# A change to a kernel

A Trainium2 kernel in raw Bass. Each change is traced through the code before it is run; then its result is given, and at the end why.

## The inputs

The reference program's inputs, by name, type and shape:

~~~text
x: float32 [32, 128, 128]
cond_1024: float32 [32, 128]
L0_cond_weight: float32 [128, 128]
L0_attn_W_qkv: float32 [128, 3072]
L0_attn_W_out: float32 [1024, 128]
L0_cond2_W_f: float32 [128, 128]
L0_cond2_b_f: float32 [128]
L0_cond2_W_i: float32 [128, 128]
L0_cond2_b_i: float32 [128]
L0_cond2_W_h: float32 [128, 128]
L0_cond2_b_h: float32 [128]
L0_ffn_cn_w1: float32 [128, 128]
L0_ffn_cn_b1: float32 [128]
L0_ffn_cn_w2: float32 [128, 64]
L0_ffn_cn_b2: float32 [64]
L0_ffn_cn_w3: float32 [64, 32]
L0_ffn_cn_b3: float32 [32]
L0_ffn_cn_w4: float32 [32, 1]
L0_ffn_cn_b4: float32 [1]
L0_ffn_gc_w1: float32 [128, 64]
L0_ffn_gc_b1: float32 [64]
L0_ffn_gc_w2: float32 [64, 32]
L0_ffn_gc_b2: float32 [32]
L0_ffn_gc_w3: float32 [32, 1]
L0_ffn_gc_b3: float32 [1]
L0_ffn_adaptive_range: float32 [1]
L1_cond_gate_w: float32 [384, 4]
L1_cond_gate_b: float32 [4]
L1_cond_time_w: float32 [128, 8]
L1_cond_time_b: float32 [8]
L1_cond_ew1: float32 [4, 128, 512]
L1_cond_eb1: float32 [4, 512]
L1_cond_ew2: float32 [4, 512, 128]
L1_cond_eb2: float32 [4, 128]
L1_cond_sw1: float32 [128, 512]
L1_cond_sb1: float32 [512]
L1_cond_sw2: float32 [512, 128]
L1_cond_sb2: float32 [128]
L1_attn_Wq: float32 [128, 128]
L1_attn_bq: float32 [128]
L1_attn_Wk: float32 [128, 128]
L1_attn_bk: float32 [128]
L1_attn_Wv: float32 [128, 128]
L1_attn_bv: float32 [128]
L1_attn_gamma: float32 [128]
L1_attn_beta: float32 [128]
L1_cond2_base_layer: float32 [128, 128]
L1_cond2_w1: float32 [128, 128]
L1_cond2_b1: float32 [128]
L1_cond2_w2: float32 [128, 2048]
L1_cond2_b2: float32 [2048]
L1_cond2_ln_g: float32 [128]
L1_cond2_ln_b: float32 [128]
L1_ffn_slot_init: float32 [64, 128]
L1_ffn_w1: float32 [256, 64]
L1_ffn_b1: float32 [64]
L1_ffn_w2: float32 [64, 64]
L1_ffn_b2: float32 [64]
L1_ffn_tau: float32 [1]
L1_ffn_Wih: float32 [384, 128]
L1_ffn_Whh: float32 [384, 128]
L1_ffn_bih: float32 [384]
L1_ffn_bhh: float32 [384]
L1_ffn_wq: float32 [128, 32]
L1_ffn_bq: float32 [32]
L1_ffn_wk: float32 [128, 32]
L1_ffn_bk: float32 [32]
L1_ffn_wv: float32 [128, 128]
L1_ffn_bv: float32 [128]
L1_ffn_ln_g: float32 [128]
L1_ffn_ln_b: float32 [128]
L1_ffn_wvp: float32 [128, 128]
L1_ffn_bvp: float32 [128]
L1_ffn_wo: float32 [128, 128]
L1_ffn_bo: float32 [128]
~~~

## The kernel

This version passes the check below. Parts that the changes do not touch are left out, as marked.

~~~python
from contextlib import ExitStack
import numpy as np
import concourse.bass as bass
from concourse import mybir
F32 = mybir.dt.float32
F32R = mybir.dt.float32r
BF16 = mybir.dt.bfloat16
ALU = mybir.AluOpType
ACTF = mybir.ActivationFunctionType
AX = mybir.AxisListType
B, T, D = 32, 128, 128
N = B * T
NEG = -1e30
COLS = [
    ("wqT", 1024), ("wkT", 1024), ("w0", 128), ("wvT", 1024), ("wout", 1024),
    ("condT", 32), ("ident", 128), ("mask", 128),
    ("wfT", 128), ("wiT", 128), ("whT", 128), ("bf", 1), ("bi", 1), ("bh", 1),
    ("cw1", 128), ("cw2", 64), ("cw3", 64), ("cw4", 256), ("cb1", 1), ("cb2", 1), ("cb3", 1), ("cb4", 1),
    ("gw1", 64), ("gw2", 32), ("gw3", 128), ("gb1", 1), ("gb2", 1), ("gb3", 1), ("ar", 1), ("twist", 128),
    ("gatew", 12), ("gateb", 4), ("timew", 8), ("timeb", 8), ("lower", 16),
    ("ew1", 2048), ("eb1", 16), ("ew2", 2048), ("eb2", 4), ("sw1", 512), ("sb1", 4), ("sw2", 512), ("sb2", 1),
    ("aq", 128), ("bq", 1), ("ak", 128), ("bk", 1), ("av", 128), ("bv", 128), ("gamma", 1), ("beta", 1),
# ... lines 23 to 33 left out
WIDE = _at
FIRST = OFF["condT"][0]
class Queue:
    def __init__(self, eng, new_sem, name):
        self.eng, self.new_sem, self.name = eng, new_sem, name
        self.seen = {}
        self.stage("s0")
    def stage(self, label):
        self.sem = self.new_sem(f"{self.name}_{label}")
        self.n = 0
    def wait(self, toks):
        need = {}
        todo = list(toks)
        while todo:
            t = todo.pop()
            if t is None:
                continue
            if isinstance(t, list):
                todo += t
                continue
            s, v = t
            if v > need.get(id(s), (s, 0))[1]:
                need[id(s)] = (s, v)
        for k, (s, v) in need.items():
            if self.seen.get(k, 0) < v:
                self.eng.wait_ge(s, v)
                self.seen[k] = v
    def do(self, make, *toks, inc=True):
        self.wait(toks)
        ins = make(self.eng)
        if not inc:
            return None
        self.n += 1
        ins.then_inc(self.sem, 1)
        return (self.sem, self.n)
    def last(self):
        return (self.sem, self.n) if self.n else None
def build(nc, xT_d, w_d, out_d):
    ctx = ExitStack()
    with ctx:
        def sb(name, shape, dt=F32):
            return ctx.enter_context(nc.sbuf_tensor(name, shape, dt))
        def new_sem(name):
            return ctx.enter_context(nc.semaphore(name))
        PB = [ctx.enter_context(nc.psum_tensor(f"PB{i}", [128, 512], F32)) for i in range(8)]
        W = sb("W", [128, WIDE - FIRST])
        XF = sb("XF", [128, N])
        HF = sb("HF", [128, N])
        XT = sb("XT", [128, N])
# ... lines 83 to 85 left out
        W1 = scope.enter_context(nc.sbuf_tensor("W1", [128, FIRST], F32))
        def w(name, rows=128, a=0, b=None):
            o, c = OFF[name]
            b = c if b is None else b
            if o < FIRST:
                return W1[0:rows, o + a:o + b]
            return W[0:rows, o - FIRST + a:o - FIRST + b]
        used = [0]
        def sm(cols):
            a = used[0]
            used[0] += cols
            assert used[0] <= 1600
            return small[:, a:a + cols]
        area = {}
        def scratch(label, cols, rcols=0):
            area["AR"] = scope.enter_context(nc.sbuf_tensor(f"AR_{label}", [128, cols], F32))
            area["RR"] = scope.enter_context(nc.sbuf_tensor(f"RR_{label}", [128, rcols], F32R)) if rcols else None
            area["a"], area["r"], area["cols"], area["rcols"] = 0, 0, cols, rcols
        def ar(cols):
            a = area["a"]
            area["a"] += cols
            assert area["a"] <= area["cols"], area
            return area["AR"][:, a:a + cols]
        def rr(cols):
            a = area["r"]
            area["r"] += cols
            assert area["r"] <= area["rcols"], area
            return area["RR"][:, a:a + cols]
# ... lines 114 to 123 left out
        def load_x(i):
            nc.sync.dma_start(XF[:, i * 1024:(i + 1) * 1024], xT_d[:, i * 1024:(i + 1) * 1024]).then_inc(s_x[i], 16)
# ... lines 126 to 132 left out
        LQ, LC, LV, LW = [(s, 16) for s in s_w]
        LX = [(s, 16) for s in s_x]
        def barrier(label, cols, rcols=0, more=()):
            toks = [e.last() for e in engines] + list(more)
            for e in engines:
                e.stage(label)
                e.wait(toks)
            scope.close()
            scratch(label, cols, rcols)
        CH = 8
        def cs(tile, c, n=512):
            return tile[:, c * n:(c + 1) * n]
        def v4(ap):
            return ap.rearrange("p (b t) -> p b t", b=4)
        ident = w("ident")
        scratch("s1", 1664, 15360)
        GS = scope.enter_context(nc.sbuf_tensor("GS", [128, 1536], F32))
# ... lines 150 to 156 left out
        AH, AL_ = rr(2048), rr(2048)
        BH, BL = rr(2048), rr(2048)
# ... lines 159 to 177 left out
        t2 = dve.do(lambda e: e.tensor_tensor(ys2, ysT, ysT, ALU.mult), t_ys)
# ... lines 179 to 183 left out
        NCH = 16
        xs, uf = ar(256), ar(256)
        UH, UL = [rr(256) for _ in range(2)], [rr(256) for _ in range(2)]
        KH = [rr(1024).rearrange("p (h b j) -> p h b j", h=4, b=2) for _ in range(3)]
        KL = [rr(1024).rearrange("p (h b j) -> p h b j", h=4, b=2) for _ in range(3)]
        VP = [cs(XT, i) for i in range(8)] + [ar(512) for _ in range(2)]
        wvo_raw = w("wvT", 128, 0, 512), w("wvT", 128, 512, 1024), w("wout", 128, 0, 512)
        SS = [W1[:, i * 512:(i + 1) * 512] for i in range(4)] + [wvo_raw[0]]
        PT = list(wvo_raw[1:])
        mx = [sm(4) for _ in range(5)]
        rc = [sm(4) for _ in range(5)]
        FG, IG, SM = GS[:, 0:512], GS[:, 512:1024], GS[:, 1024:1536]
        pj_free = {5: None, 6: t5, 7: None}
        pj_n = [0]
        def pj():
            k = 5 + pj_n[0] % 3
            pj_n[0] += 1
            return PB[k], k
# ... lines 202 to 205 left out
        def pair3(bank_ap, lh, ll, rh, rl, toks, inc=True):
            pe.do(lambda e: e.matmul(bank_ap, lh, rh, start=True, stop=False), toks, inc=False)
            pe.do(lambda e: e.matmul(bank_ap, ll, rh, start=False, stop=False), inc=False)
            return pe.do(lambda e: e.matmul(bank_ap, lh, rl, start=False, stop=True), inc=inc)
        def scaled(c):
            x3 = XF[:, c * 256:(c + 1) * 256].rearrange("p (b t) -> p b t", b=2)
            ta = pool.do(lambda e: e.tensor_tensor(xs.rearrange("p (b t) -> p b t", b=2), x3,
                                                   ysT[:, 2 * c:2 * c + 2].unsqueeze(2).broadcast_to([128, 2, 128]), ALU.mult),
                         LX[c // 4], t_ys, xs_r[0])
            xs_tok[c] = ta
        def proj_u(c):
            i = c % 2
            ta = xs_tok[c]
            bank, k = pj()
            xs_r[0] = tb = pe.do(lambda e: e.matmul(bank[:, 0:256], w("w0"), xs, start=True, stop=True), ta, pj_free[k], LQ)
            pj_free[k] = tu = dve.do(lambda e: e.tensor_tensor(uf.rearrange("p (b t) -> p b t", b=2),
                                                               bank[:, 0:256].rearrange("p (b t) -> p b t", b=2),
                                                               dT[:, 2 * c:2 * c + 2].unsqueeze(2).broadcast_to([128, 2, 128]), ALU.mult),
                                     tb, t_d, uf_r[0])
            th = act.do(lambda e: e.activation(UH[i], uf, ACTF.Copy), tu, u_readers.get(c - 2))
            uf_r[0] = tl = dve.do(lambda e: e.tensor_tensor(UL[i], uf, UH[i], ALU.subtract), th, u_readers.get(c - 2))
            tok_u[c] = [th, tl]
        def proj_v(u):
            c, g, b = units[u]
            i = c % 2
            bank, k = pj()
            sl, bl = slice(g * 512, (g + 1) * 512), slice(b * 128, (b + 1) * 128)
            u_readers[c] = tp = pair3(bank[:, :], UH[i][:, bl], UL[i][:, bl], BH[:, sl], BL[:, sl], [tok_u[c], t_B, pj_free[k]])
            pj_free[k] = tok_v[u] = act.do(lambda e: e.activation(VP[u % 10], bank[:, :], ACTF.Copy), tp, k_pv.get(u - 10))
# ... lines 235 to 249 left out
        U = len(units)
# ... lines 251 to 265 left out
        def a_E(u):
            r = u % 5
            for h in range(4):
                hl = slice(h * 128, (h + 1) * 128)
                k_exp[u] = act.do(lambda e: e.activation(SS[r][:, hl], SS[r][:, hl], ACTF.Exp, bias=mx[r][:, h:h + 1], scale=-1.0,
                                                         accum_out=rc[r][:, h:h + 1]), k_max[(u, h)], k_nrm.get(u - 5))
        def a_N(u):
            r = u % 5
            s3 = SS[r].rearrange("p (h j) -> p h j", h=4)
            t = dve.do(lambda e: e.reciprocal(rc[r], rc[r]), k_exp[u])
            k_nrm[u] = pool.do(lambda e: e.tensor_tensor(s3, s3, rc[r].unsqueeze(2).broadcast_to([128, 4, 128]), ALU.mult), t)
        def a_T(u):
            bank, r = PB[4], u % 5
            for h in range(4):
                t = pe.do(lambda e: e.transpose(bank[:, h * 128:(h + 1) * 128], SS[r][:, h * 128:(h + 1) * 128], ident),
                          k_nrm[u], k_cp.get(u - 1), LC, inc=h == 3)
            k_T[u] = t
            k_cp[u] = act.do(lambda e: e.activation(PT[u % 2], bank[:, :], ACTF.Copy), t, k_pv.get(u - 2))
        def a_PV(u):
            c, g, b = units[u]
            for h in range(4):
                hl = slice(h * 128, (h + 1) * 128)
                t = pe.do(lambda e: e.matmul(PB[2 + b][:, 0:128], VP[u % 10][:, hl], PT[u % 2][:, hl], start=(g, h) == (0, 0), stop=(g, h) == (3, 3)),
                          k_cp[u], tok_v[u], y_free.get((c - 1, b)), inc=h == 3)
            k_pv[u] = t
            if g == 3:
                q = slice((2 * c + b) * 128, (2 * c + b + 1) * 128)
                y_free[(c, b)] = dve.do(lambda e: e.tensor_tensor(XF[:, q], PB[2 + b][:, 0:128], XF[:, q], ALU.add), t, xs_tok[c])
                tok_x[c] = [y_free.get((c, 0)), y_free.get((c, 1))]
# ... lines 295 to 297 left out
            def project(wn):
                bank, k = pj()
                return bank, k, pe.do(lambda e: e.matmul(bank[:, :], w(wn), cs(XF, c), start=True, stop=True),
                                      tok_x[2 * c], tok_x[2 * c + 1], LW, pj_free[k])
# ... lines 302 to 387 left out
        t7 = dve.do(lambda e: e.tensor_scalar(ar07, w("ar"), 0.7, None, ALU.mult))
# ... lines 389 to 417 left out
        for _ in rec:
# ... lines 419 to 423 left out
        HR = later.enter_context(nc.sbuf_tensor("HR", [128, 4096], F32, side="right"))
        EH1, EL1, EH2, EL2 = rr(2048), rr(2048), rr(2048), rr(2048)
        SH1, SL1, SH2, SL2 = rr(512), rr(512), rr(512), rr(512)
        XH, XL = [rr(512) for _ in range(3)], [rr(512) for _ in range(3)]
        HH = [rr(512) for _ in range(5)]
        HL = [rr(512) for _ in range(5)]
        ar03, b4h2 = sm(1), sm(1)
        th2 = dve.do(lambda e: e.tensor_scalar(b4h2, w("cb4"), 0.5, None, ALU.mult))
        t3_ = dve.do(lambda e: e.tensor_scalar(ar03, w("ar"), 0.3, None, ALU.mult))
# ... lines 433 to 436 left out
        fr = [pj_free.get(k) for k in range(8)]
        bk = [0]
        def nb():
            k = bk[0] % 8
            bk[0] += 1
            return k
        def nbp():
            k = nb()
            return PB[k], k
        left, fin, t_agg = [12], {}, []
        tx2 = {}
        def split(hi, lo, src):
            t = act.do(lambda e: e.activation(hi, src, ACTF.Copy))
            return [t, pool.do(lambda e: e.tensor_tensor(lo, src, hi, ALU.subtract), t)]
# ... lines 451 to 510 left out
        R = 32
# ... lines 512 to 538 left out
        for _ in range(3):
# ... lines 540 to 543 left out
        YT = [cs(H1[2], s) for s in range(2)]
        sc, tmod, lg, wbc = sm(4), sm(8), sm(4), sm(128)
# ... lines 546 to 599 left out
        def tokens(ap, x):
            if x == 1:
                return bass.AP(tensor=ap.tensor, offset=ap.offset, ap=[list(ap.ap[0]), [128, 4], [84, 2], [1, 44]])
            return v4(ap)[:, :, 42:128] if x == 2 else ap
        LEN = {0: 512, 1: 352, 2: 344, 3: 512, 4: 512}
# ... lines 605 to 609 left out
        def part(c):
            i = c % 3
            t = act.do(lambda e: e.activation(XH[i], cs(XF, c), ACTF.Copy), tx2[c], x_r.get(c - 3))
            tok_x[c] = [t, dve.do(lambda e: e.tensor_tensor(XL[i], cs(XF, c), XH[i], ALU.subtract), t, x_r.get(c - 3))]
# ... lines 614 to 632 left out
        def down(c, x, k, i, toks):
# ... lines 634 to 649 left out
            L = n // 4
# ... lines 651 to 665 left out
        QS, KR = [None, None], [None, None]
        def spread(hi, lo, order, dst, s, toks, c):
            sp.wait([toks])
            for g in range(4):
                for rep in range(3):
                    src = (hi, lo)[order[rep]]
                    nc.sync.dma_start(dst[32 * rep:32 * rep + 32, g * 512:(g + 1) * 512].bitcast(F32), src[32 * g:32 * g + 32, :].bitcast(F32)).then_inc(s, 16)
            return (s, 16 * 12 * (c // 2 + 1))
        def queries(c, bank_of, free, QT, QH, QL, *toks):
            bank, k = bank_of()
            tp = pe.do(lambda e: e.matmul(bank[:, :], w("aq"), cs(HF, c), start=True, stop=True), free[k], *toks)
            free[k] = t = act.do(lambda e: e.activation(QT, bank[:, :], ACTF.Relu, bias=w("bq")), tp, r_parts.get("QT"))
            yield
            th = dve.do(lambda e: e.tensor_scalar(QH, QT, nisq8, None, ALU.mult), t, r_parts.get("q"))
            r_parts["QT"] = tl = dve.do(lambda e: e.scalar_tensor_tensor(QL, QT, nisq8, QH, ALU.mult, ALU.subtract), th, r_parts.get("q"))
            r_parts["q"] = tok_q[c] = spread(QH, QL, (0, 0, 1), QS[c % 2], s_q[c % 2], [th, tl, last_s.get(c - 2)], c)
            yield
        def keys(c, bank_of, free, KT, KMB, KH, KL, *toks):
            bank, k = bank_of()
            tp = pe.do(lambda e: e.matmul(bank[:, :], ones, cs(HF, c), start=True, stop=True), free[k], *toks)
            free[k] = tm = dve.do(lambda e: e.tensor_scalar(KMB, bank[:, :], 0.0, None, ALU.not_equal), tp, r_parts.get("KMB"))
            bank, k = bank_of()
            tp = pe.do(lambda e: e.matmul(bank[:, :], w("ak"), cs(HF, c), start=True, stop=True), free[k])
# ... lines 689 to 692 left out
            yield
            r_parts["KT"] = tl = dve.do(lambda e: e.tensor_tensor(KL, KT, KH, ALU.subtract), th, r_parts.get("k"))
            r_parts["k"] = tok_k[c] = spread(KH, KL, (0, 1, 0), KR[c % 2], s_k[c % 2], [th, tl, last_ks.get(c - 2)], c)
            yield
        ahead = [0]
        def bank67():
            k = 6 + ahead[0] % 2
            ahead[0] += 1
            return PB[k], k
        def ahead_of_attention():
            later.close()
            QS[0] = later.enter_context(nc.sbuf_tensor("QS0", [128, 2048], F32R, side="right"))
            KR[0] = later.enter_context(nc.sbuf_tensor("KR0", [128, 2048], F32R, side="right"))
            raw = [w("ew1", 128, i * 512, (i + 1) * 512) for i in range(3)]
            yield from queries(0, bank67, pbf, raw[0], XH[2], XL[2], acc[0], x_r[5], t_ws, [fin[p] for p in range(4)])
            while 7 not in x_r:
                yield
            yield from keys(0, bank67, pbf, raw[1], raw[2], XH[0], XL[0], x_r[6])
        jobs = [(0, 4), (1, 4), (2, 4)] + [(c, x) for c in range(2) for x in range(4)] + [(c, x) for c in range(2, CH) for x in ((4, 0, 1, 2, 3) if c > 2 else range(4))]
        def experts():
            part(0)
# ... lines 714 to 719 left out
            for n, (c, x) in enumerate(jobs + [(0, 0)]):
                if n == 1:
                    part(2)
                if 2 <= c < CH - 1 and x == 2 and n < len(jobs):
                    part(c + 1)
                if n == 3:
# ... lines 726 to 744 left out
        while live or starts or rec:
# ... lines 746 to 763 left out
            for _ in range(3 if left[0] < 4 else 1):
                if splits and rec is None:
                    hi, lo, src, k = splits.pop()
                    t_ws.append(split(cs(hi, k), cs(lo, k), cs(src, k)))
        barrier("s5", 12432, 9216, [tok_q[0], tok_k[0]])
        QT, KT, KMB = ar(512), ar(512), ar(512)
        X2 = [ar(512) for _ in range(2)]
        VT = [ar(128) for _ in range(2)]
        VY = [ar(272) for _ in range(3)]
        SS = [ar(512) for _ in range(6)]
        PT = [ar(512) for _ in range(2)]
        LN = [ar(512) for _ in range(2)]
        GG = [ar(512) for _ in range(2)]
        XA = ar(256).rearrange("p (b r) -> p b r", r=8)
        XBP = [ar(128) for _ in range(2)]
        HX = ar(2048)
        QH, QL, KH, KL = rr(512), rr(512), rr(512), rr(512)
        QS[1], KR[1] = rr(2048), rr(2048)
        KS = [rr(512).rearrange("p (h j) -> p h j", h=4) for _ in range(6)]
# ... lines 783 to 792 left out
        def proj5(c):
# ... lines 794 to 798 left out
            for b in range(4):
                tp = pe.do(lambda e: e.transpose(bank[:, b * 128:(b + 1) * 128], HF[:, c * 512 + b * 128:c * 512 + (b + 1) * 128], ident),
                           pj_free[k], inc=b == 3)
            pj_free[k] = tok_x2[c] = act.do(lambda e: e.activation(X2[i], bank[:, :], ACTF.Copy), tp, x2_r.get(c - 2))
            yield
            t = dve.do(lambda e: e.tensor_reduce(xsum[:, 4 * c:4 * c + 4], v4(X2[i]), AX.X, ALU.add), tok_x2[c])
            ta = dve.do(lambda e: e.tensor_scalar(qm[:, 4 * c:4 * c + 4], xsum[:, 4 * c:4 * c + 4], 0.0, None, ALU.not_equal), t)
            tok_m[c] = dve.do(lambda e: e.tensor_scalar(iqm[:, 4 * c:4 * c + 4], qm[:, 4 * c:4 * c + 4], -1.0, 1.0, ALU.mult, ALU.add), ta)
            yield
        def projv(q):
            c = q // 4
            bank, k = pj()
            v_r[c] = tp = pe.do(lambda e: e.matmul(bank[:, 0:128], HF[:, q * 128:(q + 1) * 128], w("av"), start=True, stop=True), pj_free[k])
            pj_free[k] = t = dve.do(lambda e: e.tensor_tensor(VT[q % 2], bank[:, 0:128], w("bv"), ALU.add), tp, tok_v.get(q - 2))
            vv = VY[q % 3][:, 0:144].rearrange("p (h v) -> p h v", v=9)
            ta = dve.do(lambda e: e.tensor_scalar(vv[:, :, 0:8], VT[q % 2].rearrange("p (h v) -> p h v", v=8), 0.0,
                                                  qm[:, q:q + 1], ALU.max, ALU.mult), t, tok_m[c], ov[q % 3], last_pv.get(q - 3))
            tok_v[q] = [ta, dve.do(lambda e: e.tensor_copy(vv[:, :, 8:9], qm[:, q:q + 1].unsqueeze(1).broadcast_to([128, 16, 1])),
                                   tok_m[c], last_pv.get(q - 3))]
        units = [(q, g) for q in range(32) for g in range(4)]
        U = len(units)
        k_max, k_exp, k_T, k_cp, k_S, k_ks = ({} for _ in range(6))
        bank_free, bn_r, ln_w, ln_free = {}, {}, {}, {}
        def b_K(u):
            q, g = units[u]
            c, b = q // 4, q % 4
            last_ks[c] = k_ks[u] = pool.do(lambda e: e.tensor_tensor(
                KS[u % 6][0:96, :, :], KR[c % 2][0:96, g * 512 + b * 128:g * 512 + (b + 1) * 128].unsqueeze(1).broadcast_to([96, 4, 128]),
                w("hm", 96).unsqueeze(2).broadcast_to([96, 4, 128]), ALU.mult), tok_k[c], k_S.get(u - 6))
        def b_S(u):
            q, g = units[u]
            c, b = q // 4, q % 4
            bank, r = PB[u % 2], u % 6
            last_s[c] = k_S[u] = t = pe.do(lambda e: e.matmul(bank[:, :].rearrange("p (h j) -> p h j", h=4),
                                                              QS[c % 2][0:96, g * 512 + b * 128:g * 512 + (b + 1) * 128], KS[r][0:96, :, :],
                                                              start=True, stop=True), tok_q[c], k_ks[u], k_max.get(u - 2))
            for h in range(4):
                hl = slice(h * 128, (h + 1) * 128)
                k_max[(u, h)] = k_max[u] = dve.do(lambda e: e.tensor_tensor_reduce(SS[r][:, hl], bank[:, hl], w("mask"), 1.0, 3.0e38, ALU.add, ALU.min,
                                                                                   mx[r][:, h:h + 1]), t, k_T.get(u - 6))
        def b_E(u):
            r = u % 6
            for h in range(4):
                hl = slice(h * 128, (h + 1) * 128)
                k_exp[u] = act.do(lambda e: e.activation(SS[r][:, hl], SS[r][:, hl], ACTF.Exp, bias=mx[r][:, h:h + 1], scale=-1.0), k_max[(u, h)])
        k_pv = {}
        def b_T(u):
            bank, r = PB[4], u % 6
            for h in range(4):
                t = pe.do(lambda e: e.transpose(bank[:, h * 128:(h + 1) * 128], SS[r][:, h * 128:(h + 1) * 128], ident),
                          k_exp[u], k_cp.get(u - 1), inc=h == 3)
            k_T[u] = t
            k_cp[u] = act.do(lambda e: e.activation(PT[u % 2], bank[:, :], ACTF.Copy), t, k_pv.get(u - 2))
        def b_PV(u):
            q, g = units[u]
            c, b = q // 4, q % 4
            bank = PB[2 + q % 2]
            for h in range(4):
                o = 9 * (4 * g + h)
                t = pe.do(lambda e: e.matmul(bank[:, o:o + 96], PT[u % 2][:, h * 128:(h + 1) * 128], VY[q % 3][:, o:o + 96], start=True, stop=True),
                          k_cp[u], tok_v[q], ov[q % 3], bank_free.get(q - 2), inc=h == 3)
            k_pv[u] = t
            last_pv[q] = t
        def b_N(q):
# ... lines 863 to 865 left out
            sl = cs(LN[c % 2], b, 128)
            t = dve.do(lambda e: e.tensor_scalar(r.unsqueeze(2), o3[:, :, 8:9], iqm[:, q:q + 1], None, ALU.add), last_pv[q], tok_m[c])
            t = dve.do(lambda e: e.reciprocal(r, r), t)
            t = dve.do(lambda e: e.tensor_scalar(r, r, qm[:, q:q + 1], None, ALU.mult), t)
            bank_free[q] = t = dve.do(lambda e: e.tensor_tensor(sl.rearrange("p (h v) -> p h v", h=16), o3[:, :, 0:8],
                                                                r.unsqueeze(2).broadcast_to([128, 16, 8]), ALU.mult), t, ln_free.get(c - 2))
            x2_r[c] = t = dve.do(lambda e: e.tensor_tensor(sl, sl, cs(X2[c % 2], b, 128), ALU.add), t, tok_x2[c])
            t = dve.do(lambda e: e.bn_stats(bns[q % 2], sl), t)
# ... lines 874 to 876 left out
        def spread_hidden():
            t = pool.do(lambda e: e.memset(HX, 0.0))
            for r in range(8):
                t_hx = pool.do(lambda e: e.tensor_copy(hx4[:, r, :, r:r + 1], hT.unsqueeze(2)), t, t_hid)
            return t_hid, t_hx
        def factors(t_h, t_hx):
# ... lines 883 to 886 left out
            for r in range(8):
                pj_free[k] = t = dve.do(lambda e: e.tensor_scalar(XA[:, :, r:r + 1], bank[:, 32 * r:32 * r + 32].unsqueeze(2), w("lb2a", 128, r, r + 1), None, ALU.add), tp)
            t_xa.append(t)
            yield
# ... lines 891 to 899 left out
        def finish(c):
            q0 = 4 * c
            bn = [bn_r[q0 + b] for b in range(4)]
            t_b = pool.do(lambda e: e.tensor_tensor(cs(XF, c), cs(XF, c), w("beta").broadcast_to([128, 512]), ALU.add))
            t_r = pool.do(lambda e: e.tensor_scalar(rstd[:, q0:q0 + 4].unsqueeze(2), m3[:, q0:q0 + 4, 1:2], 1e-8, None, ALU.add), bn)
            t_r = pool.do(lambda e: e.tensor_tensor(rstd[:, q0:q0 + 4], rstd[:, q0:q0 + 4], mhalf, ALU.pow), t_r, t_half)
            yield
            for b in range(4):
                sl = cs(LN[c % 2], b, 128)
                t = dve.do(lambda e: e.tensor_scalar(sl, sl, m3[:, q0 + b, 0:1], rstd[:, q0 + b:q0 + b + 1], ALU.subtract, ALU.mult), t_r, bn)
            yield
            yield
# ... lines 912 to 919 left out
            for b in range(4):
                tp = pe.do(lambda e: e.transpose(bank[:, b * 128:(b + 1) * 128], XF[:, (q0 + b) * 128:(q0 + b + 1) * 128], ident), t, pj_free[k], inc=b == 3)
            pj_free[k] = tx3[c] = act.do(lambda e: e.activation(cs(XT, c), bank[:, :], ACTF.Copy), tp)
            yield
            hh, i = c // 4, c % 2
            bank, k = pj()
            tp = pe.do(lambda e: e.matmul(bank[:, :], XA[:, 16 * hh:16 * hh + 16, :].rearrange("p b r -> p (b r)"), cs(XF, c), start=True, stop=True),
                       t_xa, t, pj_free[k])
            pj_free[k] = tg = dve.do(lambda e: e.tensor_tensor(v4(GG[i]), v4(bank[:, :]),
                                                               w("bm16", 128, 4 * (c % 4), 4 * (c % 4) + 4).unsqueeze(2).broadcast_to([128, 4, 128]), ALU.mult),
                                     tp, r_gg.get(c - 2))
            yield
# ... lines 932 to 943 left out
        for _ in proj5(0):
# ... lines 945 to 950 left out
        bank, k = pj()
# ... lines 952 to 981 left out
                fill.pop(0)
        later.close()
        H1all = later.enter_context(nc.sbuf_tensor("H1", [128, 4096], F32, side="right"))
        H1 = [cs(H1all, c) for c in range(8)]
        t_h1 = pool.do(lambda e: e.memset(H1all[64:65, :], 1.0), last_s[6], pool.last())
        th1 = []
        def hidden():
            free = [k_max[U - 2], k_max[U - 1]]
            for c in range(CH):
                while c not in tx4:
                    yield
                k = c % 2
                tp = pe.do(lambda e: e.matmul(PB[k][0:64, :], w("fw1a"), cs(HF, c), start=True, stop=True), free[k], tx4[c])
                free[k] = t = act.do(lambda e: e.activation(H1[c][0:64, :], PB[k][0:64, :], ACTF.Gelu, bias=b1e[0:64, :]), tp, t_b1)
                th1.append(t)
                yield
        rest = hidden()
        for _ in range(5):
            next(rest, None)
        for f in fill:
            for _ in f:
                next(rest, None)
        for _ in rest:
            pass
        barrier("s7", 21504)
        fr = [None] * 8
        bk = [0]
        AL = ar(2048)
        ATT = ar(2048)
        XTM = ar(32 * 129).rearrange("p (q d) -> p q d", d=129)
        LG = [ar(256) for _ in range(2)]
        MR = [ar(256) for _ in range(2)]
        hn, wvo, bvo = ar(64), ar(128), ar(128)
        tiles = [[ar(512) for _ in range(5)] for _ in range(4)]
        tinv, br, bz, nq = sm(1), sm(1), sm(1), sm(1)
        m8 = [sm(32) for _ in range(2)]
        sums = [sm(4) for _ in range(2)]
        t_one = pool.do(lambda e: e.memset(XTM[:, :, 128:129], 1.0))
        t_bo = [pool.do(lambda e, c=c: e.tensor_tensor(v4(cs(XT, c)), v4(cs(XT, c)), w("bo").unsqueeze(1).broadcast_to([128, 4, 128]), ALU.add))
                for c in range(CH)]
        t = dve.do(lambda e: e.tensor_scalar(tinv, w("tau"), -1.0, None, ALU.mult))
        t = dve.do(lambda e: e.tensor_tensor(tinv, tinv, w("tau"), ALU.max), t)
        t = dve.do(lambda e: e.tensor_scalar(tinv, tinv, 0.1, None, ALU.add), t)
        t_ti = dve.do(lambda e: e.reciprocal(tinv, tinv), t)
        bih, bhh = w("bih"), w("bhh")
        t_bs = []
        for dst, g in ((br, 0), (bz, 1)):
            t = dve.do(lambda e: e.tensor_tensor(dst, bih[:, g:g + 1], bhh[:, g:g + 1], ALU.add))
            t_bs.append(dve.do(lambda e: e.tensor_scalar(dst, dst, 0.5, None, ALU.mult), t))
        sc7 = float(32.0 ** -0.5)
        t_nq = dve.do(lambda e: e.tensor_scalar(nq, w("fbq"), -sc7, None, ALU.mult))
        k = nb()
        tp = pe.do(lambda e: e.matmul(PB[k][:, 0:64], w("whhT", 128, 256, 384), w("slotT"), start=True, stop=True), fr[k])
        fr[k] = t_hn = dve.do(lambda e: e.tensor_scalar(hn, PB[k][:, 0:64], bhh[:, 2:3], 0.5, ALU.add, ALU.mult), tp)
        k = nb()
        tp = pe.do(lambda e: e.matmul(PB[k][:, 0:128], w("wvpT"), w("wo"), start=True, stop=True), fr[k], inc=False)
        tp = pe.do(lambda e: e.matmul(PB[k][:, 128:256], w("bvp").broadcast_to([128, 128]), w("wo"), start=True, stop=True))
        t_vo = act.do(lambda e: e.activation(wvo, PB[k][:, 0:128], ACTF.Copy), tp)
        fr[k] = t_bvo = dve.do(lambda e: e.tensor_copy(bvo, PB[k][:, 128:256]), tp, t_vo)
        txm, tal, tatt = {}, {}, {}
        r_lg, r_mr, r_m8 = [None, None], [None, None], [None, None]
        def b4(ap):
            return ap.rearrange("p (b s) -> p b s", b=4)
        def route(c):
            i = c % 2
            k = nb()
            for b in range(4):
                tl = pe.do(lambda e: e.matmul(PB[k][:, b * 64:(b + 1) * 64], H1[c][0:65, b * 128:(b + 1) * 128], w("fw2", 65), start=True, stop=True),
                           th1[c], t_h1, fr[k], inc=b == 3)
            lg = PB[k][:, 0:256]
            kx = nb()
            for b in range(4):
                q = 4 * c + b
                tp = pe.do(lambda e: e.transpose(PB[kx][:, b * 128:(b + 1) * 128], HF[:, q * 128:(q + 1) * 128], ident), fr[kx], inc=b == 3)
            fr[kx] = txm[c] = act.do(lambda e: e.activation(XTM[:, 4 * c:4 * c + 4, 0:128], v4(PB[kx][:, :]), ACTF.Copy), tp)
            tq = [dve.do(lambda e: e.max(m8[i][:, 8 * b:8 * b + 8], lg[:, b * 64:(b + 1) * 64]), tl, r_m8[i]) for b in range(4)]
            top = b4(m8[i])[:, :, 0:1].broadcast_to([128, 4, 64])
            t2 = dve.do(lambda e: e.tensor_tensor(b4(LG[i]), b4(lg), top, ALU.subtract), tq, r_lg[i])
            for b in range(4):
                sl = slice(b * 64, (b + 1) * 64)
                tr = dve.do(lambda e: e.match_replace(out=MR[i][:, sl], in_to_replace=m8[i][:, 8 * b:8 * b + 8], in_values=lg[:, sl], imm_value=-3.0e38),
                            tq[b], r_mr[i])
            r_m8[i] = [t2, tr]
            fr[k] = t = dve.do(lambda e: e.tensor_tensor(MR[i], MR[i], lg, ALU.not_equal), tr)
            t2 = act.do(lambda e: e.activation(LG[i], LG[i], ACTF.Exp, scale=tinv), t2, t_ti)
            yield
            for b in range(4):
                sl = slice(b * 64, (b + 1) * 64)
                o = c * 256 + b * 64
                ta = dve.do(lambda e: e.tensor_tensor_reduce(AL[:, o:o + 64], LG[i][:, sl], MR[i][:, sl], 1.0, 0.0, ALU.mult, ALU.add,
                                                             sums[i][:, b:b + 1]), t2, t)
            r_lg[i] = r_mr[i] = ta
            t = dve.do(lambda e: e.reciprocal(sums[i], sums[i]), ta)
            al = AL[:, c * 256:(c + 1) * 256]
            tal[c] = dve.do(lambda e: e.tensor_tensor(b4(al), b4(al), sums[i].unsqueeze(2).broadcast_to([128, 4, 64]), ALU.mult), t)
            yield
            k = nb()
            for p in range(2):
                tp = pe.do(lambda e: e.transpose(PB[k][:, p * 128:(p + 1) * 128], al[:, p * 128:(p + 1) * 128], ident), tal[c], fr[k], inc=p == 1)
            fr[k] = tatt[c] = act.do(lambda e: e.activation(ATT[:, c * 256:(c + 1) * 256], PB[k][:, 0:256], ACTF.Copy), tp)
        def v8(ap):
            return ap.rearrange("p (b s) -> p b s", b=8)
        sp.stage("s7")
        pm = w("pmask")
        def slots(n):
            ra, rb = route(2 * n), route(2 * n + 1)
            next(ra)
            yield
            next(rb)
            next(ra)
            yield
            next(rb)
            next(ra, None)
            yield
            next(rb, None)
            T2, T3, SN, VV, VS = tiles[n]
            SI, T1 = cs(HF, 2 * n), cs(HF, 2 * n + 1)
            hf_free = [txm[2 * n], txm[2 * n + 1], th1[2 * n], th1[2 * n + 1]]
            dn, mx7, sm7, rs7, bn7, mv7 = sm(4), sm(4), sm(4), sm(4), sm(24), sm(8)
            pairs = [slice(p * 128, (p + 1) * 128) for p in range(4)]
            ts = []
            for hf in range(2):
                k = nb()
                for p in range(2):
                    for hh in range(2):
                        q = 8 * n + 4 * hf + 2 * p + hh
                        tp = pe.do(lambda e: e.matmul(PB[k][64 * hh:64 * hh + 64, 129 * p:129 * p + 129], AL[:, q * 64:(q + 1) * 64], XTM[:, q, :],
                                                      start=True, stop=True), tal[q // 4], txm[q // 4], t_one, fr[k], inc=(p, hh) == (1, 1))
                b3 = PB[k][:, 0:258].rearrange("p (q d) -> p q d", d=129)
                d2 = dn[:, 2 * hf:2 * hf + 2]
                t = dve.do(lambda e: e.tensor_scalar(d2.unsqueeze(2), b3[:, :, 128:129], 1e-8, None, ALU.add), tp)
                t = dve.do(lambda e: e.reciprocal(d2, d2), t)
                fr[k] = t = dve.do(lambda e: e.tensor_tensor(T2[:, 256 * hf:256 * hf + 256].rearrange("p (q d) -> p q d", d=128), b3[:, :, 0:128],
                                                             d2.unsqueeze(2).broadcast_to([128, 2, 128]), ALU.mult), t)
                ts.append(t)
            yield
            k = nb()
            for p in range(4):
                tp = pe.do(lambda e: e.transpose(PB[k][:, pairs[p]], T2[:, pairs[p]], ident), ts[p // 2], fr[k], inc=p == 3)
            fr[k] = t = act.do(lambda e: e.activation(SI, PB[k][:, :], ACTF.Copy), tp, hf_free)
            yield
            tg = []
            sb_ = w("slotT").unsqueeze(1).broadcast_to([128, 8, 64])
            for g, dst, bias in ((0, T1, br), (1, T2, bz)):
                k = nb()
# ... lines 1127 to 1132 left out
            yield
            t = dve.do(lambda e: e.scalar_tensor_tensor(v8(T1), v8(T1), 1.0, hn.unsqueeze(1).broadcast_to([128, 8, 64]), ALU.add, ALU.mult), tg[0], t_hn)
            fr[k] = t = dve.do(lambda e: e.tensor_tensor(T1, T1, PB[k][:, :], ALU.add), t, tp)
            tn = act.do(lambda e: e.activation(T3, T1, ACTF.Tanh, bias=bih[:, 2:3]), t)
            yield
            t = dve.do(lambda e: e.tensor_tensor(v8(SN), sb_, v8(T3), ALU.subtract), tn)
            t = dve.do(lambda e: e.scalar_tensor_tensor(SN, T2, 1.0, SN, ALU.add, ALU.mult), t, tg[1])
            tsn = dve.do(lambda e: e.scalar_tensor_tensor(SN, SN, 0.5, T3, ALU.mult, ALU.add), t)
            yield
            k = nb()
            tp = pe.do(lambda e: e.matmul(PB[k][0:32, :], w("fwq"), SN, start=True, stop=True), fr[k], tsn)
            fr[k] = tq = act.do(lambda e: e.activation(T1[0:32, :], PB[k][0:32, :], ACTF.Identity, bias=nq[0:32, :], scale=-sc7), tp, t_nq, tn)
            k = nb()
            tp = pe.do(lambda e: e.matmul(PB[k][0:32, :], w("fwk"), SN, start=True, stop=True), fr[k])
            fr[k] = tk = act.do(lambda e: e.activation(T2[0:32, :], PB[k][0:32, :], ACTF.Identity, bias=w("fbk", 32)), tp, tsn)
            kv = nb()
            for p in range(4):
                tv = pe.do(lambda e: e.matmul(PB[kv][:, pairs[p]], SN[:, pairs[p]], w("fwv"), start=True, stop=True), fr[kv], inc=p == 3)
            fr[kv] = tv = dve.do(lambda e: e.tensor_tensor(v4(VV), v4(PB[kv][:, :]), w("fbv").unsqueeze(1).broadcast_to([128, 4, 128]), ALU.add), tv)
            yield
            k = nb()
            for p in range(4):
                tp = pe.do(lambda e: e.matmul(PB[k][:, pairs[p]], T1[0:32, pairs[p]], T2[0:32, pairs[p]], start=True, stop=True), fr[k], tq, tk, inc=p == 3)
            te = []
            for p in range(4):
# ... lines 1158 to 1162 left out
            for p in range(4):
                tp = pe.do(lambda e: e.transpose(PB[k][:, pairs[p]], T3[:, pairs[p]], ident), te, fr[k], inc=p == 3)
            fr[k] = t = act.do(lambda e: e.activation(SI, PB[k][:, :], ACTF.Copy), tp)
            k = nb()
            for p in range(4):
                ty = pe.do(lambda e: e.transpose(PB[k][:, pairs[p]], SN[:, pairs[p]], ident), fr[k], inc=p == 3)
            fr[k] = ty = act.do(lambda e: e.activation(T1, PB[k][:, :], ACTF.Copy), ty, tp)
            tr = dve.do(lambda e: e.reciprocal(sm7, sm7), te)
            yield
            k = nb()
# ... lines 1173 to 1175 left out
            for p in range(4):
                fr[k] = t = dve.do(lambda e: e.scalar_tensor_tensor(T1[:, pairs[p]], PB[k][:, pairs[p]], sm7[:, p:p + 1], T1[:, pairs[p]], ALU.mult, ALU.add), tp, tr, ty)
                ta.append(t)
            ta = [dve.do(lambda e, p=p: e.bn_stats(bn7[:, 6 * p:6 * p + 6], T1[:, pairs[p]]), ta[p]) for p in range(4)]
            for p in range(4):
                tb.append(dve.do(lambda e: e.bn_aggr(mv7[:, 2 * p:2 * p + 2], bn7[:, 6 * p:6 * p + 6]), ta[p]))
            t = pool.do(lambda e: e.tensor_scalar(rs7.unsqueeze(2), mv7.rearrange("p (q s) -> p q s", s=2)[:, :, 1:2], 1e-5, None, ALU.add), tb)
            t = pool.do(lambda e: e.tensor_tensor(rs7, rs7, mhalf, ALU.pow), t)
            yield
            for p in range(4):
                tl = dve.do(lambda e: e.tensor_scalar(T1[:, pairs[p]], T1[:, pairs[p]], mv7[:, 2 * p:2 * p + 1], rs7[:, p:p + 1], ALU.subtract, ALU.mult), t, tb)
            yield
            k = nb()
            for p in range(4):
                tp = pe.do(lambda e: e.transpose(PB[k][:, pairs[p]], T1[:, pairs[p]], ident), tl, fr[k], inc=p == 3)
            fr[k] = t = act.do(lambda e: e.activation(T2, PB[k][:, :], ACTF.Identity, bias=w("flnb"), scale=w("flng")), tp)
            yield
            k = nb()
            for p in range(4):
                tp = pe.do(lambda e: e.matmul(PB[k][:, pairs[p]], T2[:, pairs[p]], wvo, start=True, stop=True), t, t_vo, fr[k], inc=p == 3)
            fr[k] = t = dve.do(lambda e: e.tensor_tensor(v4(VS), v4(PB[k][:, :]), bvo.unsqueeze(1).broadcast_to([128, 4, 128]), ALU.add), tp, t_bvo)
            yield
            for c in (2 * n, 2 * n + 1):
                ks = [nb(), nb()]
                for p in range(2):
                    for hh in range(2):
                        m = 2 * c + p
                        ml = pairs[m % 4]
                        tp = pe.do(lambda e: e.matmul(PB[ks[hh]][:, p * 128:(p + 1) * 128], ATT[64 * hh:64 * hh + 64, m * 128:(m + 1) * 128],
                                                      VS[64 * hh:64 * hh + 64, ml], start=True, stop=True),
                                   t, tatt[c], fr[ks[0]], fr[ks[1]], inc=(p, hh) == (1, 1))
                x4 = cs(XT, c).rearrange("p (q hh t) -> p q hh t", q=2, hh=2)
                tx = []
                for hh in range(2):
                    fr[ks[hh]] = ta = dve.do(lambda e: e.tensor_tensor(x4[:, :, hh, :], x4[:, :, hh, :],
                                                                       PB[ks[hh]][:, 0:256].rearrange("p (q t) -> p q t", q=2), ALU.add), tp, t_bo[c])
                    tx.append(ta)
                sp.wait([tx])
                nc.sync.dma_start(out_d[4 * c:4 * c + 4, :, :].rearrange("b t d -> t b d"), v4(cs(XT, c))).then_inc(s_out, 16)
                yield
        starts, live = [slots(n) for n in range(4)], []
        while starts or live:
            if starts:
                live.append(starts.pop(0))
            for gnr in list(live):
                if next(gnr, "over") == "over":
                    live.remove(gnr)
        nc.sync.wait_ge(s_out, 16 * CH)
def pack(inp):
    f = np.float32
    wide = np.zeros((128, WIDE), f)
    def put(name, a):
        o, c = OFF[name]
        a = np.asarray(a)
        assert a.shape[1] == c, (name, a.shape)
        wide[0:a.shape[0], o:o + c] = a
    def col(name, a):
        put(name, np.asarray(a).reshape(-1, 1))
    def row(name, a, rows=128):
        a = np.asarray(a).reshape(1, -1)
        put(name, np.broadcast_to(a, (rows, a.shape[1])))
    def blocks(a, n):
        a = np.asarray(a)
        return a.reshape(n, 128, a.shape[-1]).transpose(1, 0, 2).reshape(128, -1)
    put("condT", np.asarray(inp["cond_1024"]).T)
# ... lines 1241 to 1254 left out
    both = np.zeros((128, 64), f)
# ... lines 1256 to 1258 left out
    both = np.zeros((64, 256), f)
# ... lines 1260 to 1263 left out
    col("cb2", np.tile(np.asarray(inp["L0_ffn_cn_b2"]), 2))
    col("cb3", np.tile(np.asarray(inp["L0_ffn_cn_b3"]), 2))
    row("cb4", inp["L0_ffn_cn_b4"])
    for k in (1, 2):
        put(f"gw{k}", inp[f"L0_ffn_gc_w{k}"])
        col(f"gb{k}", inp[f"L0_ffn_gc_b{k}"])
    put("gw3", np.broadcast_to(np.asarray(inp["L0_ffn_gc_w3"]), (32, 128)))
    row("gb3", inp["L0_ffn_gc_b3"])
    row("ar", inp["L0_ffn_adaptive_range"])
    tw = np.zeros((128, 128), f)
    r = np.arange(32)
# ... lines 1275 to 1313 left out
    put("lb2b", np.tile(b2[1].T, (16, 1)))
# ... lines 1315 to 1337 left out
    put("wo", inp["L1_ffn_wo"])
    row("bo", inp["L1_ffn_bo"])
    put("pmask", np.where(i // 64 == j // 64, f(0), f(-NEG)))
    xT = np.ascontiguousarray(np.asarray(inp["x"]).reshape(N, D).T)
    return {"in_xT": xT, "in_w": wide}
def kernel(**inputs):
    import concourse.bacc as _bacc
    from concourse.bass_utils import run_bass_kernel_spmd as _run
    nc = _bacc.Bacc("TRN2", target_bir_lowering=False, num_devices=1)
    arrays = pack(inputs)
    aps = [nc.dram_tensor(n, a.shape, F32, kind="ExternalInput").ap() for n, a in arrays.items()]
    out = nc.dram_tensor("out_0", (B, T, D), F32, kind="ExternalOutput").ap()
    build(nc, *aps, out)
    r = _run(nc, [arrays], core_ids=[0])
    return r.results[0]["out_0"]
~~~

## The check

Each version is built for the chip and then run in the instruction-level simulator with its race detector on. The run must end, and the outputs must be finite and agree with the reference within bounds. A version can fail by a data race, a semaphore race, a deadlock, NaN or inf, wrong values, a read of memory that it has not written, or a refusal by the build. The simulator fills memory that was never written with NaN and refuses most reads of bytes that still belong to an earlier tile.

## Change 1, to the kernel above

~~~diff
--- before.py
+++ after.py
@@ -1003,13 +1003,14 @@
                 next(rest, None)
         for _ in rest:
             pass
-        barrier("s7", 21504)
+        barrier("s7", 22016)
         fr = [None] * 8
         bk = [0]
         AL = ar(2048)
         ATT = ar(2048)
         XTM = ar(32 * 129).rearrange("p (q d) -> p q d", d=129)
         LG = [ar(256) for _ in range(2)]
+        LS = [ar(256) for _ in range(2)]
         MR = [ar(256) for _ in range(2)]
         hn, wvo, bvo = ar(64), ar(128), ar(128)
         tiles = [[ar(512) for _ in range(5)] for _ in range(4)]
@@ -1017,8 +1018,6 @@
         m8 = [sm(32) for _ in range(2)]
         sums = [sm(4) for _ in range(2)]
         t_one = pool.do(lambda e: e.memset(XTM[:, :, 128:129], 1.0))
-        t_bo = [pool.do(lambda e, c=c: e.tensor_tensor(v4(cs(XT, c)), v4(cs(XT, c)), w("bo").unsqueeze(1).broadcast_to([128, 4, 128]), ALU.add))
-                for c in range(CH)]
         t = dve.do(lambda e: e.tensor_scalar(tinv, w("tau"), -1.0, None, ALU.mult))
         t = dve.do(lambda e: e.tensor_tensor(tinv, tinv, w("tau"), ALU.max), t)
         t = dve.do(lambda e: e.tensor_scalar(tinv, tinv, 0.1, None, ALU.add), t)
@@ -1056,13 +1055,15 @@
             fr[kx] = txm[c] = act.do(lambda e: e.activation(XTM[:, 4 * c:4 * c + 4, 0:128], v4(PB[kx][:, :]), ACTF.Copy), tp)
             tq = [dve.do(lambda e: e.max(m8[i][:, 8 * b:8 * b + 8], lg[:, b * 64:(b + 1) * 64]), tl, r_m8[i]) for b in range(4)]
             top = b4(m8[i])[:, :, 0:1].broadcast_to([128, 4, 64])
-            t2 = dve.do(lambda e: e.tensor_tensor(b4(LG[i]), b4(lg), top, ALU.subtract), tq, r_lg[i])
+            ts = act.do(lambda e: e.activation(LS[i], lg, ACTF.Copy), tl, r_mr[i])
+            t2 = pool.do(lambda e: e.tensor_tensor(b4(LG[i]), b4(LS[i]), top, ALU.subtract), tq, ts, r_lg[i])
             for b in range(4):
                 sl = slice(b * 64, (b + 1) * 64)
                 tr = dve.do(lambda e: e.match_replace(out=MR[i][:, sl], in_to_replace=m8[i][:, 8 * b:8 * b + 8], in_values=lg[:, sl], imm_value=-3.0e38),
                             tq[b], r_mr[i])
             r_m8[i] = [t2, tr]
-            fr[k] = t = dve.do(lambda e: e.tensor_tensor(MR[i], MR[i], lg, ALU.not_equal), tr)
+            fr[k] = [tr, ts]
+            t = dve.do(lambda e: e.tensor_tensor(MR[i], MR[i], LS[i], ALU.not_equal), tr, ts)
             t2 = act.do(lambda e: e.activation(LG[i], LG[i], ACTF.Exp, scale=tinv), t2, t_ti)
             yield
             for b in range(4):
@@ -1073,7 +1074,7 @@
             r_lg[i] = r_mr[i] = ta
             t = dve.do(lambda e: e.reciprocal(sums[i], sums[i]), ta)
             al = AL[:, c * 256:(c + 1) * 256]
-            tal[c] = dve.do(lambda e: e.tensor_tensor(b4(al), b4(al), sums[i].unsqueeze(2).broadcast_to([128, 4, 64]), ALU.mult), t)
+            tal[c] = pool.do(lambda e: e.tensor_tensor(b4(al), b4(al), sums[i].unsqueeze(2).broadcast_to([128, 4, 64]), ALU.mult), t)
             yield
             k = nb()
             for p in range(2):
@@ -1095,6 +1096,8 @@
             yield
             next(rb, None)
             T2, T3, SN, VV, VS = tiles[n]
+            for c in (2 * n, 2 * n + 1):
+                t_bo[c] = pool.do(lambda e: e.tensor_tensor(v4(cs(XT, c)), v4(cs(XT, c)), w("bo").unsqueeze(1).broadcast_to([128, 4, 128]), ALU.add))
             SI, T1 = cs(HF, 2 * n), cs(HF, 2 * n + 1)
             hf_free = [txm[2 * n], txm[2 * n + 1], th1[2 * n], th1[2 * n + 1]]
             dn, mx7, sm7, rs7, bn7, mv7 = sm(4), sm(4), sm(4), sm(4), sm(24), sm(8)
@@ -1213,6 +1216,7 @@
                 sp.wait([tx])
                 nc.sync.dma_start(out_d[4 * c:4 * c + 4, :, :].rearrange("b t d -> t b d"), v4(cs(XT, c))).then_inc(s_out, 16)
                 yield
+        t_bo = {}
         starts, live = [slots(n) for n in range(4)], []
         while starts or live:
             if starts:
~~~

### Trace

1. The hunks, in order.
- Stage s7 scratch grows from 21504 to 22016 fp32 columns.
- New `LS`, two SBUF buffers of 256 columns from `ar`.
- The eight `t_bo` pool adds on `XT` leave the start of s7.
- In `route`: a new ScalarE copy `ts` reads `lg` (`PB[k][:, 0:256]`) into `LS[i]`. The subtract `t2` moves from `dve` to `pool` and reads `LS[i]` and `m8[i]`.
- `fr[k]` becomes `[tr, ts]`; the `not_equal` reads `LS[i]` in place of `lg`.
- `tal[c]` moves from `dve` to `pool`; it reads `sums[i]` and `AL`.
- `t_bo[c]` is issued inside `slots(n)` for c = 2n, 2n+1.
- `t_bo = {}` is set before the generators start.

2. Does the scratch fit its own assert? AL 2048, ATT 2048, XTM 4128, LG 512, LS 512, MR 512, hn/wvo/bvo 320, tiles 20 × 512 = 10240. The sum is 20320, under 22016. Growth is 2 KiB per partition; s5 takes 12432 + 9216 = 21648 columns plus right-side tensors. The full total cannot be formed, since lines 83 to 85 are left out.

3. Are the new operands legal? `ts` is ScalarE, PSUM in, SBUF out. The pool `t2` reads `LS[i]` and `top` (a view of `m8[i]` in `small`) and writes `LG[i]`, all SBUF. The pool `tal[c]` touches `AL` and `sums`, also SBUF. The Trainium skill, "PSUM — Partial Sum Buffer", bars GpSimd from PSUM, and the copy into `LS` keeps it out. `[tr, ts]` is a list, which `Queue.wait` unpacks with `todo += t`.

4. Who touches bank `PB[k]` in `route(0)`? The earlier `nb()` calls take banks 0 and 1, so `route(0)` has k = 2, kx = 3; `route(1)` has k = 4, kx = 5. In the passing code the accesses to `PB[2]` after the four matmuls (token `tl`) are all on `dve`: four `max`, the subtract, four `match_replace`, the `not_equal`. One engine reads the bank. After the change the readers are:
- `dve` `max(m8[i]..., lg[:, b * 64:(b + 1) * 64])`, waits `tl, r_m8[i]`.
- `act` `activation(LS[i], lg, ACTF.Copy)`, waits `tl, r_mr[i]`.
- `dve` `match_replace(... in_values=lg[:, sl] ...)`, waits `tq[b], r_mr[i]`.

5. Does anything order `ts` against those VectorE reads? For c = 0, `r_m8[0]` and `r_mr[0]` are `None`. So `ts` waits on `tl` alone, and so does each `max`. The ScalarE instruction before `ts` is the `txm[0]` copy, which waits on the PE transposes into `PB[3]`; earlier ones (`t_vo`) wait on PE tokens only. No `dve` token of `route(0)` reaches ScalarE before `ts`. In the other direction, `max` and `match_replace` never wait on `ts`; the first `dve` wait on it is the `not_equal` with `tr, ts`, issued after all eight PSUM reads. The pool `t2` waits on both `tq` and `ts`, but it comes after them and orders neither. ScalarE and VectorE therefore read columns 0:256 of `PB[2]`, all 128 partitions, with no semaphore between them. The Trainium skill, "PSUM — Partial Sum Buffer", states that any two engines on one bank and quadrant at once raise `PSUM_COLLISION`, a ScalarE read with a VectorE read included. The passing code pays for this rule itself: `t_bvo` on `dve` waits on `t_vo` before reading other columns of the same bank. The new copy has no such wait.

6. Later trips. For c = 1 the tokens are `None` again, on `PB[4]`. For c = 2 and up, `r_mr[i]` is `ta` of chunk c − 2, a `dve` token older than the `max` of chunk c, so the pair stays unordered through c = 7.

7. Release of the bank. `fr[k] = [tr, ts]` holds the last `match_replace` and the copy. `tr` waits on `tq[3]`, and its semaphore count lies above the other seven reads. The next PE writer waits for both engines, so the bank's reuse is covered.

8. Reuse of `LS[i]`. Readers in chunk c are the pool `t2` and the `not_equal` `t`. `ta` waits on `t2` (by then the Exp, which waited on the pool subtract) and on `t`. `ts` of chunk c + 2 waits on `r_mr[i]`. Is that token set when `route(2)` starts? The driver runs round 1: `slots(0)` does `next(ra)`, first part of `route(0)`. Round 2: `slots(0)` does the first part of `route(1)` and the second part of `route(0)`, which sets `r_mr[0]`; then `slots(1)` starts `route(2)`. The token is in place, and `ts` writes `LS[i]` before any read.

9. Reuse of `m8[i]` and `LG[i]`. `r_m8[i] = [t2, tr]` is taken before `t2` is rebound, so it holds the pool subtract, and the next `max` waits for it. The pool write of `LG[i]` waits on `r_lg[i]`, which is `ta`.

10. Reuse of `sums[i]`. `tal[0]` reads `sums[0]`, now on `pool`, waiting on the reciprocal `t`. The next writer is the `tensor_tensor_reduce` of `route(2)`, issued in round 3, waiting on `t2, t`. Is it behind `tal[0]`? Its `t2` is the Exp of chunk 2, which waits on the pool subtract of chunk 2. On the pool queue, round 2 issues the subtract of chunk 1, then `tal[0]`, then the subtract of chunk 2. The token's count on the pool semaphore thus includes the increment of `tal[0]`. For i = 1: round 3 issues `tal[1]` in `slots(0)`, then the subtract of chunk 3 in `slots(1)`, and the reduce of chunk 3 comes in round 4. The pattern repeats for later n. The chain rests on a count and on the queue order, not on a direct wait, and it holds as counted.

11. Readers of `AL`. The transposes wait on `tal[c]`, and the matmuls in `slots` on `tal[q // 4]`; both tokens now name the pool semaphore and still follow the write.

12. The moved `t_bo`. The removed block carried no waits beyond the barrier, which the pool queue already passed. `cs(XT, c)` is not touched in the printed s7 lines until the add that waits on `t_bo[c]`. The lambda is called at once inside `do`, so `c` is current. `t_bo` is bound before the first `next`. Lines 1127 to 1132, 1158 to 1162 and 1173 to 1175 of `slots` are left out.

13. Cycles. Every new wait names an instruction issued earlier in program order, so no queue waits on a later one.

14. Weighing. The SBUF hand-offs of steps 7 to 12 close on printed waits. One fault remains: step 5, two engines reading `PB[2]` in `route(0)` with no order, present in every chunk and independent of schedule as a missing edge. The values would be right if the reads never met, so a detector blind to read pairs would pass the version. The forecast is a PSUM bank conflict between `ts` and the `max` or `match_replace` reads, reported as a race in the first `route`.

Verdict before the run: it fails with a data race (chance of passing: 17 in 100).

### Result

The version failed with a data race.

~~~text
PsumBankConflict: PSUM bank conflict (core 0): Activation READ(PB2) and the earlier DVE READ(PB2) both use PSUM bank 2, partitions 0-31, and nothing orders them: the earlier instruction is DVE instruction #3532 and engine Activation is only synchronized with DVE instructions through #3513.
Prior Instruction I-16083 : DVE MatchReplace wait:S[dve_s7]>=15 out=[dt.float32@AR_s7_set+9440:[[22016, 128], [1, 64]]] in=[dt.float32@small_set+1338:[[1600, 128], [1, 8]], dt.float32@PB2_set+192:[[512, 128], [1, 64]]] imm_value=-3e+38  update:S[dve_s7]++1
Current Instruction I-16072 : ACT Activation out=[dt.float32@AR_s7_set+8736:[[22016, 128], [1, 256]]] in=[dt.float32@PB2_set:[[512, 128], [1, 256]], 0, 1, 0] func=ActivationFunctionType.Copy  update:S[act_s7]++1
~~~

## Trying a fix

Step 5 found it: `ts` is the Activation READ of PB2, and DVE instruction #3532, a `match_replace` reading columns from 192, is unordered with it. A repair must leave bank `PB[k]` one reader after `tl`; letting VectorE read `LS[i]` does that for `max` too.

~~~diff
--- before.py
+++ after.py
@@ -1054,14 +1054,14 @@
                 tp = pe.do(lambda e: e.transpose(PB[kx][:, b * 128:(b + 1) * 128], HF[:, q * 128:(q + 1) * 128], ident), fr[kx], inc=b == 3)
             fr[kx] = txm[c] = act.do(lambda e: e.activation(XTM[:, 4 * c:4 * c + 4, 0:128], v4(PB[kx][:, :]), ACTF.Copy), tp)
-            tq = [dve.do(lambda e: e.max(m8[i][:, 8 * b:8 * b + 8], lg[:, b * 64:(b + 1) * 64]), tl, r_m8[i]) for b in range(4)]
+            ts = act.do(lambda e: e.activation(LS[i], lg, ACTF.Copy), tl, r_mr[i])
+            tq = [dve.do(lambda e: e.max(m8[i][:, 8 * b:8 * b + 8], LS[i][:, b * 64:(b + 1) * 64]), ts, r_m8[i]) for b in range(4)]
             top = b4(m8[i])[:, :, 0:1].broadcast_to([128, 4, 64])
-            ts = act.do(lambda e: e.activation(LS[i], lg, ACTF.Copy), tl, r_mr[i])
             t2 = pool.do(lambda e: e.tensor_tensor(b4(LG[i]), b4(LS[i]), top, ALU.subtract), tq, ts, r_lg[i])
             for b in range(4):
                 sl = slice(b * 64, (b + 1) * 64)
-                tr = dve.do(lambda e: e.match_replace(out=MR[i][:, sl], in_to_replace=m8[i][:, 8 * b:8 * b + 8], in_values=lg[:, sl], imm_value=-3.0e38),
+                tr = dve.do(lambda e: e.match_replace(out=MR[i][:, sl], in_to_replace=m8[i][:, 8 * b:8 * b + 8], in_values=LS[i][:, sl], imm_value=-3.0e38),
                             tq[b], r_mr[i])
             r_m8[i] = [t2, tr]
-            fr[k] = [tr, ts]
+            fr[k] = ts
             t = dve.do(lambda e: e.tensor_tensor(MR[i], MR[i], LS[i], ALU.not_equal), tr, ts)
             t2 = act.do(lambda e: e.activation(LG[i], LG[i], ACTF.Exp, scale=tinv), t2, t_ti)
~~~

`ts` becomes the only reader of `PB[k]` after `tl`, so `fr[k] = ts` releases the bank. `max`, `match_replace` and `not_equal` see the same fp32 copy. The next `ts` on `LS[i]` waits on `ta`, whose DVE count covers the added reads. No space is added and no cycle arises, since `ts` waits on earlier work only. The remaining risk is a hidden fault in the pool hand-offs of `sums[i]`, `AL` or `t_bo`, which recount as ordered. Chance of passing: 88 in 100.

The patched version passed the check.

The run confirms the order for every `route` chunk in the simulator; it was not run on a chip. The patch cures the fault and keeps the pool moves. It gives up `max` running ahead of `ts`. "A repair must leave bank `PB[k]` one reader after `tl`" is too strong: two readers are safe when one waits for the other, as `t_bvo` does for `t_vo`. The run tested the hunks only together.

## Why change 1 failed

The rule: two engines may not use one PSUM bank and quadrant unordered, reads included. The simulator enforces it, and the Trainium skill, "PSUM — Partial Sum Buffer", states it. Before the change, these VectorE reads were safe because only `dve` read the bank after `tl`.

A run on a chip would go wrong where the reads overlap in time: that page reports error status 1004, and that colliding readers mostly get wrong data.

The trace in hindsight. Step 5 decided it, and the result settles the doubt of step 14: the detector reports read against read. These counts hold on recount: the scratch sum of step 2, the bank numbers of step 4 and the round order of steps 8 and 10. The message does not name the `max` reads, though they were equally unordered; the patched version moves them to `LS[i]` as well.

Step 2 left the space total open and step 12 rested partly on left-out lines; the build accepted the size, and the patched version passed. Step 10's indirect chain on `sums[i]` is kept, since the subtract and `tal[c]` stay on `pool`, and that version passed in the simulator.

To carry over. When a change adds a PSUM access on another engine, list the other engines' accesses to the same bank and quadrant and check that waits order each such pair, directly or through a chain, even if both only read and both wait on the same matmul.
